# Key loads split into three parts and paced by the TensorE instruction stream, with the SP engine's transfer schedule rebuilt around it

A Trainium2 kernel in raw Bass, reviewed for correctness before it was run.

## The reference

~~~python
import numpy as np
import jax
import jax.numpy as jnp
def _softmax(x, axis=-1):
    return jax.nn.softmax(x, axis=axis)
def _gelu(x):
    return jax.nn.gelu(x, approximate=True)
def _silu(x):
    return jax.nn.silu(x)
def _sigmoid(x):
    return jax.nn.sigmoid(x)
def _layernorm(x, axis=-1, eps=1e-05):
    m = jnp.mean(x, axis=axis, keepdims=True)
    v = jnp.var(x, axis=axis, keepdims=True)
    return (x - m) / jnp.sqrt(v + eps)
def _scatter_add(tgt, idx, src, axis=0):
    return tgt.at[idx].add(src)
def _segment_sum(src, seg, n):
    return jax.ops.segment_sum(src, seg, n)
kernel_name = 'mk_rec_standalone_d1_rec_r8_ef249e'
def setup_inputs(seed: int=0):
    np.random.seed(seed)
    _w = jnp.asarray
    def _rec_inputs():
        import jax
        import jax.numpy as jnp
        _rk = jax.random.key(seed)
        r_q = -9.80646e-05 + 1.00041 * jax.random.normal(jax.random.fold_in(_rk, 1), (2048, 128), jnp.float32)
        r_k = -9.97791e-05 + 0.999858 * jax.random.normal(jax.random.fold_in(_rk, 2), (2048, 200, 128), jnp.float32)
        r_mask = jax.random.randint(jax.random.fold_in(_rk, 3), (2048, 200), 0, 2, jnp.int32)
        return (r_q, r_k, r_mask)
    r_q, r_k, r_mask = _rec_inputs()
    def _L0_rec_setup():
        import jax, jax.numpy as jnp
        import numpy as np
        B, L, D, H = (512, 200, 128, 64)
        NEG = -1000000000.0
        key = jax.random.key(seed)
        ks = jax.random.split(key, 6)
        q = jax.random.normal(ks[0], (B, D), dtype=jnp.float32)
        k = jax.random.normal(ks[1], (B, L, D), dtype=jnp.float32)
        mask = jax.random.randint(ks[2], (B, L), 0, 2, dtype=jnp.int32)
        W1 = jax.random.normal(ks[3], (4 * D, H), dtype=jnp.float32) * (1.0 / np.sqrt(4 * D))
        b1 = jnp.zeros((H,), dtype=jnp.float32)
        alpha = jnp.full((1,), 0.25, dtype=jnp.float32)
        W2 = jax.random.normal(ks[4], (H, 1), dtype=jnp.float32) * (1.0 / np.sqrt(H))
        b2 = jnp.zeros((1,), dtype=jnp.float32)
        return {'q': q, 'k': k, 'mask': mask, 'W1': W1, 'b1': b1, 'alpha': alpha, 'W2': W2, 'b2': b2}
    _L0_rec_all = _L0_rec_setup()
    _L0_rec_in = {k: v for k, v in _L0_rec_all.items() if k in ('W1', 'b1', 'alpha', 'W2', 'b2')}
    del _L0_rec_all
    return {'r_q': r_q, 'r_k': r_k, 'r_mask': r_mask, 'L0_rec_W1': _L0_rec_in['W1'], 'L0_rec_b1': _L0_rec_in['b1'], 'L0_rec_alpha': _L0_rec_in['alpha'], 'L0_rec_W2': _L0_rec_in['W2'], 'L0_rec_b2': _L0_rec_in['b2']}
def reference(r_q, r_k, r_mask, L0_rec_W1, L0_rec_b1, L0_rec_alpha, L0_rec_W2, L0_rec_b2):
    import jax
    import jax.numpy as jnp
    def _L0_rec_ref(q, k, mask, W1, b1, alpha, W2, b2):
        import jax, jax.numpy as jnp
        import numpy as np
        B, L, D, H = (512, 200, 128, 64)
        NEG = -1000000000.0
        qe = jnp.broadcast_to(q[:, None, :], k.shape)
        feat = jnp.concatenate([qe, k, qe - k, qe * k], axis=-1)
        h = feat @ W1 + b1
        h = jnp.where(h >= 0, h, alpha[0] * h)
        a = (h @ W2 + b2)[..., 0]
        a = jnp.where(mask == 0, jnp.float32(NEG), a)
        w = jax.nn.softmax(a, axis=-1)
        return jnp.einsum('bl,bld->bd', w, k)
    y = _L0_rec_ref(r_q, r_k, r_mask, L0_rec_W1, L0_rec_b1, L0_rec_alpha, L0_rec_W2, L0_rec_b2)
    return y
_drawn_inputs = setup_inputs
def setup_inputs(seed=0):
    import zlib
    import numpy as np
    out = dict(_drawn_inputs(seed))
    spreads = {'L0_rec_b1': (0.0, 0.275)}
    factors = {}
    for name, (base, spread) in spreads.items():
        noise = np.random.default_rng([zlib.crc32(name.encode()), seed]).standard_normal(out[name].shape)
        drawn = base * np.exp(spread * noise) if base else spread * noise
        out[name] = jnp.asarray(drawn.astype(out[name].dtype))
    for name, factor in factors.items():
        out[name] = (out[name] * factor).astype(out[name].dtype)
    return out
~~~

## The kernel before

This version passed the check below.

~~~python
from contextlib import ExitStack
import concourse.bass as bass
from concourse import mybir
F32 = mybir.dt.float32
I32 = mybir.dt.int32
ALU = mybir.AluOpType
ACT = mybir.ActivationFunctionType
AX_X = mybir.AxisListType.X
P = 128
B, L, D, H = 2048, 200, 128, 64
SUB = 16
KP = P // SUB
J = L // KP
TILES = B // SUB
GT = 4
GROUPS = TILES // GT
SLOTS = 10
LAG = 6
AHEAD = SLOTS - LAG - 1
STEPS = TILES + LAG + 2
QUADS = 4
QP = P // QUADS
HALF_Q = QP // 2
BQ = SUB // QUADS
CD = D // QP
HALVES = 2
PAIRS = 4
TBUF = 3
CUTS = [0, 6, 12, 18, J]
HEAD_J = 12
HSETS = 3
NEG = -1000000000.0
def ge(eng, sem, value):
    if value > 0:
        eng.wait_ge(sem, value)
def attention_pooling(nc, r_q, r_k, r_mask, W1, b1, alpha, W2, b2, out):
    k_tiles = r_k.rearrange("(n b) (i j) d -> n (b i) (j d)", b=SUB, i=KP)
    mask_rows = r_mask.rearrange("(g s c w) l -> g c s w l", s=GT, c=QUADS, w=BQ)
    out_rows = out.rearrange("(g s c w) d -> g c s w d", s=GT, c=QUADS, w=BQ)
    q_rows = r_q.rearrange("(t y a w) d -> a y t (w d)", y=QP, a=QUADS, w=BQ)
    w1_rows = W1.rearrange("(f x) h -> x f h", x=QP)
    probs_dram = nc.dram_tensor("probs_scratch", [2, P, L], F32, kind="Internal").ap()
    probs_tiles = probs_dram.rearrange("x (c h s w) (i j) -> x h s c (w i) j", c=QUADS, h=2, s=GT, i=KP)[:, 0]
    with ExitStack() as ctx:
        def sb(name, shape, dt=F32):
            return ctx.enter_context(nc.sbuf_tensor(name, shape, dt))
        def ps(name, shape):
            return ctx.enter_context(nc.psum_tensor(name, shape, F32))
        def sem(name):
            return ctx.enter_context(nc.semaphore(name))
        keys = sb("keys", [P, SLOTS, J * D])
        keysT = sb("keysT", [P, TBUF, J * P])
        weff = sb("weff", [P, 2, BQ, CD, H])
        act = sb("act", [P, HALVES, QUADS, L])
        masks = sb("masks", [P, 2, L], I32)
        logits = sb("logits", [P, L])
        expd = sb("expd", [P, 2, L])
        probs_k = sb("probs_k", [P, 2, GT, J])
        pool_w = sb("pool_w", [P, 2, J, SUB])
        parts = sb("parts", [P, GT, D])
        pooled = sb("pooled", [P, 2, D])
        neg_max = sb("neg_max", [P, 1])
        exp_sum = sb("exp_sum", [P, 2])
        inv_sum = sb("inv_sum", [P, 2])
        own_b = sb("own_b", [P, SUB])
        quad_b = sb("quad_b", [P, SUB])
        place = sb("place", [P, GT, P])
        neg = sb("neg", [P, L])
        nshift = sb("nshift", [P, GROUPS])
        qX = sb("qX", [P, TILES, BQ, CD])
        wq = sb("wq", [P, CD, H])
        wk = sb("wk", [P, CD, H])
        al = sb("al", [P, 1])
        al1 = sb("al1", [P, 1])
        sgn2 = sb("sgn2", [P, 1])
        sgn = sb("sgn", [P, 1])
        wp = sb("wp", [P, CD, H])
        b1s = sb("b1s", [P, 1])
        b1c = sb("b1c", [P, 1])
        b2c = sb("b2c", [P, 1])
        w2c = sb("w2c", [P, 1])
        w2win = sb("w2win", [P, 2 * HALF_Q - 2])
        biast = sb("biast", [P, TILES, HALVES, QUADS])
        hP = ps("hP", [P, 6, 512])
        scoreP = ps("scoreP", [P, 512])
        poolP = ps("poolP", [P, 512])
        keys_in = [sem(f"keys_in{x}") for x in range(SLOTS)]
        mask_in = [sem(f"mask_in{x}") for x in range(2)]
        q_in = sem("q_in")
        w1_in = sem("w1_in")
        params_in = sem("params_in")
        consts_base = sem("consts_base")
        consts_done = sem("consts_done")
        zeroed = sem("zeroed")
        fold = sem("fold")
        qx_done = sem("qx_done")
        bias_mm = sem("bias_mm")
        bias_done = sem("bias_done")
        shift_mm = sem("shift_mm")
        keysT_done = sem("keysT_done")
        weffq_done = sem("weffq_done")
        weff_done = sem("weff_done")
        main_done = sem("main_done")
        t_done = sem("t_done")
        act_done = sem("act_done")
        score_done = sem("score_done")
        logits_ready = sem("logits_ready")
        scores_read = sem("scores_read")
        max_done = sem("max_done")
        exp_done = sem("exp_done")
        inv_done = sem("inv_done")
        probs_out = sem("probs_out")
        probs_in = [sem(f"probs_in{x}") for x in range(2 * GT)]
        poolw_done = sem("poolw_done")
        part_done = sem("part_done")
        parts_done = sem("parts_done")
        pooled_done = sem("pooled_done")
        pooled_moved = sem("pooled_moved")
        out_done = [sem(f"out_done{x}") for x in range(2)]
        w1 = act[:].rearrange("p k a l -> p (k a l)")[:, 0:4 * CD * H].rearrange("p (f c h) -> p f c h", f=4, c=CD)
        bias = keysT[:, 2, 0:TILES * HALVES * QUADS].rearrange("p (n k a) -> p n k a", k=HALVES, a=QUADS)
        q_sb = keys[:, SLOTS - 1, 0:B // P * D]
        block = ctx.enter_context(nc.Block())
        @block.sync
        def _(sp):
            def load_keys(n):
                sp.dma_start(keys[:, n % SLOTS, :], k_tiles[n]).then_inc(keys_in[n % SLOTS], 16)
            def load_mask(g):
                for c in range(QUADS):
                    sp.dma_start(masks[QP * c:QP * c + HALF_Q, g % 2, :],
                                 mask_rows[g, c]).then_inc(mask_in[g % 2], 16)
            sp.dma_start(al[:], alpha.rearrange("(a b) -> a b", b=1).broadcast_to([P, 1])).then_inc(params_in, 16)
            sp.dma_start(b2c[:], b2.rearrange("(a b) -> a b", b=1).broadcast_to([P, 1])).then_inc(params_in, 16)
            for r in range(2):
                sp.dma_start(b1c[H * r:H * r + H, :], b1.rearrange("(a b) -> a b", b=1)).then_inc(params_in, 16)
                sp.dma_start(w2c[H * r:H * r + H, :], W2).then_inc(params_in, 16)
            for a in range(QUADS):
                sp.dma_start(q_sb[QP * a:QP * a + QP, :].rearrange("y (t e) -> y t e", e=BQ * D),
                             q_rows[a]).then_inc(q_in, 16)
            for a in range(QUADS):
                sp.dma_start(w1[QP * a:QP * a + QP].rearrange("x f c h -> x (f c) h"),
                             w1_rows).then_inc(w1_in, 16)
            load_keys(0)
            for n in range(1, SLOTS):
                if n == 3:
                    sp.wait_ge(zeroed, 1)
                    load_mask(0)
                    load_mask(1)
                if n == SLOTS - 1:
                    sp.wait_ge(qx_done, 1)
                load_keys(n)
            for n in range(STEPS):
                if SLOTS <= n + AHEAD < TILES:
                    sp.wait_ge(part_done, n + AHEAD - SLOTS + 1)
                    load_keys(n + AHEAD)
                g = n // GT - 1
                if n % GT == 1 and 0 <= g < GROUPS - 2:
                    sp.wait_ge(scores_read, g + 1)
                    load_mask(g + 2)
                if n % GT == 0 and 0 <= g < GROUPS:
                    sp.wait_ge(exp_done, g + 1)
                    ge(sp, poolw_done, (g - 1) * GT)
                    sp.dma_start(probs_dram[g % 2], expd[:, g % 2, :]).then_inc(probs_out, 16)
                    sp.wait_ge(probs_out, (g + 1) * 16)
                    for t in range(GT):
                        sp.dma_start(probs_k[:, g % 2, t, :], probs_tiles[g % 2, t]
                                     ).then_inc(probs_in[GT * (g % 2) + t], 16)
                m = n - 1 - LAG
                if m % GT == GT - 1 and 0 <= m < TILES:
                    g = m // GT
                    sp.wait_ge(pooled_moved, g + 1)
                    for c in range(QUADS):
                        sp.dma_start(out_rows[g, c], pooled[QP * c:QP * c + HALF_Q, g % 2, :]
                                     ).then_inc(out_done[g % 2], 16)
            for x in range(2):
                sp.wait_ge(out_done[x], 16 * QUADS * (GROUPS // 2))
        @block.gpsimd
        def _(pool):
            g_ = nc.gpsimd
            def weights(n):
                ge(pool, weff_done, n)
                ge(pool, main_done, PAIRS * (n - 1))
                g_.tensor_tensor(weff[:, n % 2, :, :, :], qX[:, n, :, :].unsqueeze(3).broadcast_to([P, BQ, CD, H]),
                                 wp[:].unsqueeze(1).broadcast_to([P, BQ, CD, H]), ALU.mult
                                 ).then_inc(weffq_done, 1)
                pool.wait_ge(weffq_done, n + 1)
                g_.tensor_tensor(weff[:, n % 2, :, :, :], weff[:, n % 2, :, :, :],
                                 wk[:].unsqueeze(1).broadcast_to([P, BQ, CD, H]), ALU.add
                                 ).then_inc(weff_done, 1)
            g_.memset(own_b[:], 1.0).then_inc(consts_base, 1)
            g_.memset(quad_b[:], 0.0).then_inc(consts_base, 1)
            g_.memset(place[:], 0.0).then_inc(consts_base, 1)
            pool.wait_ge(fold, 7)
            pool.wait_ge(qx_done, 1)
            weights(0)
            pool.wait_ge(consts_base, 3)
            g_.affine_select(out=own_b[:], in_=own_b[:], compare_op=ALU.is_ge, fill=0.0, base=0,
                             pattern=[[-KP, SUB]], channel_multiplier=1).then_inc(consts_base, 1)
            pool.wait_ge(consts_base, 4)
            g_.affine_select(out=own_b[:], in_=own_b[:], compare_op=ALU.is_ge, fill=0.0, base=KP - 1,
                             pattern=[[KP, SUB]], channel_multiplier=-1).then_inc(consts_base, 1)
            for c in range(QUADS):
                pool.wait_ge(consts_base, 5 + c)
                g_.affine_select(out=quad_b[:], in_=quad_b[:], compare_op=ALU.not_equal, fill=1.0,
                                 base=-QP * c, pattern=[[-1, SUB]], channel_multiplier=1
                                 ).then_inc(consts_base, 1)
            pool.wait_ge(consts_base, 5 + QUADS)
            for t in range(GT):
                g_.tensor_copy(place[:, t, :].rearrange("p (c z) -> p c z", c=QUADS)[:, :, BQ * t:BQ * t + BQ],
                               quad_b[:].rearrange("p (c w) -> p c w", c=QUADS)).then_inc(consts_done, 1)
            for n in range(STEPS):
                if n + 1 < TILES:
                    weights(n + 1)
                m = n + 1 - LAG
                if 0 <= m < TILES:
                    g, t = m // GT, m % GT
                    pool.wait_ge(probs_in[GT * (g % 2) + t], (g // 2 + 1) * 16)
                    ge(pool, part_done, m - 1)
                    g_.tensor_tensor(pool_w[:, m % 2, :, :],
                                     probs_k[:, g % 2, t, :].unsqueeze(2).broadcast_to([P, J, SUB]),
                                     own_b[:].unsqueeze(1).broadcast_to([P, J, SUB]), ALU.mult
                                     ).then_inc(poolw_done, 1)
        @block.scalar
        def _(act_e):
            a_ = nc.scalar
            def scale_pair(p):
                if not 0 <= p < PAIRS * TILES:
                    return
                n, k, pair = p // PAIRS, p // 2 % 2, p % 2
                act_e.wait_ge(main_done, p + 1)
                if pair == 0:
                    ge(act_e, score_done, HALVES * (n - 1) + k + 1)
                for a in (2 * pair, 2 * pair + 1):
                    a_.activation(act[:, k, a, :], hP[:, 2 * (p % HSETS) + a % 2, 0:L], ACT.Identity,
                                  bias=biast[:, n, k, a:a + 1], scale=al[:]).then_inc(t_done, 1)
            def fill(g):
                a_.activation(logits[:], neg[:], ACT.Identity, bias=nshift[:, g:g + 1]).then_inc(logits_ready, 1)
            a_.preload_act_table(ACT.Exp)
            act_e.wait_ge(bias_done, QUADS + 1)
            for n in range(STEPS):
                m = n - 1 - LAG
                if 0 <= m < TILES:
                    act_e.wait_ge(part_done, m + 1)
                    ge(act_e, pooled_done, m // GT)
                    a_.activation(parts[:, m % GT, :], poolP[:, 0:D], ACT.Copy).then_inc(parts_done, 1)
                scale_pair(PAIRS * n - 1)
                scale_pair(PAIRS * n)
                if n == 0:
                    act_e.wait_ge(fold, 11)
                    fill(0)
                g = n // GT - 1
                if n % GT == 0 and 0 <= g < GROUPS:
                    act_e.wait_ge(max_done, g + 1)
                    ge(act_e, probs_out, (g - 1) * 16)
                    ge(act_e, inv_done, g - 1)
                    a_.activation(expd[:, g % 2, :], logits[:], ACT.Exp, bias=neg_max[:],
                                  accum_out=exp_sum[:, g % 2:g % 2 + 1]).then_inc(exp_done, 1)
                    if g + 1 < GROUPS:
                        act_e.wait_ge(exp_done, g + 1)
                        fill(g + 1)
                if m % GT == GT - 1 and 0 <= m < TILES:
                    g = m // GT
                    act_e.wait_ge(pooled_done, g + 1)
                    act_e.wait_ge(inv_done, g + 1)
                    ge(act_e, out_done[g % 2], g // 2 * 16 * QUADS)
                    a_.activation(pooled[:, g % 2, :], poolP[:, D:2 * D], ACT.Copy,
                                  scale=inv_sum[:, g % 2:g % 2 + 1]).then_inc(pooled_moved, 1)
                scale_pair(PAIRS * n + 1)
                scale_pair(PAIRS * n + 2)
        @block.vector
        def _(dve):
            v_ = nc.vector
            def transpose_piece(n, piece):
                if n >= TILES:
                    return
                if piece == 0:
                    dve.wait_ge(keys_in[n % SLOTS], (n // SLOTS + 1) * 16)
                    ge(dve, main_done, PAIRS * (n + 1 - TBUF))
                j0, j1 = CUTS[piece:piece + 2]
                v_.transpose(keysT[:, n % TBUF, j0 * D:j1 * D], keys[:, n % SLOTS, j0 * D:j1 * D]).then_inc(keysT_done, 1)
            def activate(p):
                if not 0 <= p < PAIRS * TILES:
                    return
                k, pair = p // 2 % 2, p % 2
                dve.wait_ge(t_done, 2 * p + 2)
                bank = 2 * (p % HSETS)
                v_.tensor_tensor(act[:, k, 2 * pair:2 * pair + 2, :], hP[:, bank:bank + 2, 0:L],
                                 act[:, k, 2 * pair:2 * pair + 2, :], ALU.max).then_inc(act_done, 1)
            def mask_scores(g):
                dve.wait_ge(score_done, HALVES * GT * (g + 1))
                dve.wait_ge(logits_ready, g + 1)
                dve.wait_ge(mask_in[g % 2], (g // 2 + 1) * (16 * QUADS))
                v_.copy_predicated(logits[:].rearrange("p (i j) -> p i j", i=KP),
                                   masks[:, g % 2, :].rearrange("p (i j) -> p i j", i=KP),
                                   scoreP[:, 0:L].rearrange("p (j i) -> p i j", i=KP)
                                   ).then_inc(scores_read, 1)
                dve.wait_ge(scores_read, g + 1)
                ge(dve, exp_done, g)
                v_.tensor_reduce(neg_max[:], logits[:], AX_X, ALU.max, negate=True).then_inc(max_done, 1)
            v_.memset(masks[:].rearrange("p a l -> p (a l)"), 0).then_inc(zeroed, 1)
            v_.memset(scoreP[:], 0.0)
            v_.memset(poolP[:], 0.0)
            v_.memset(w2win[:], 0.0).then_inc(zeroed, 1)
            v_.memset(neg[:], NEG).then_inc(zeroed, 1)
            dve.wait_ge(q_in, 16 * QUADS)
            v_.transpose(qX[:].rearrange("p (t y) w c -> p t (w c) y", y=QP), q_sb).then_inc(qx_done, 1)
            dve.wait_ge(w1_in, 16 * QUADS)
            dve.wait_ge(params_in, 6 * 16)
            v_.tensor_scalar(sgn2[:], al[:], 1.0, 2.0, ALU.is_le, ALU.mult).then_inc(fold, 1)
            v_.tensor_tensor(wq[:], w1[:, 0, :, :], w1[:, 2, :, :], ALU.add).then_inc(fold, 1)
            v_.tensor_tensor(wk[:], w1[:, 1, :, :], w1[:, 2, :, :], ALU.subtract).then_inc(fold, 1)
            dve.wait_ge(fold, 1)
            v_.tensor_scalar(sgn[:], sgn2[:], 1.0, None, ALU.subtract).then_inc(fold, 1)
            dve.wait_ge(fold, 4)
            v_.tensor_scalar(wk[:], wk[:], sgn[:], None, ALU.mult).then_inc(fold, 1)
            v_.tensor_scalar(wp[:], w1[:, 3, :, :], sgn[:], None, ALU.mult).then_inc(fold, 1)
            v_.tensor_scalar(wq[:], wq[:], sgn[:], None, ALU.mult).then_inc(fold, 1)
            v_.tensor_scalar(b1s[:], b1c[:], sgn[:], None, ALU.mult).then_inc(fold, 1)
            v_.tensor_scalar(al1[:], al[:], 1.0, None, ALU.subtract).then_inc(fold, 1)
            dve.wait_ge(zeroed, 2)
            for r in range(2):
                mm = v_.tensor_scalar(w2win[H * r:H * r + H, HALF_Q - 2 + r:HALF_Q - 1 + r], w2c[H * r:H * r + H, :],
                                      sgn[H * r:H * r + H, :], None, ALU.mult)
            mm.then_inc(fold, 1)
            for piece in range(2):
                transpose_piece(0, piece)
            dve.wait_ge(bias_mm, 1)
            dve.wait_ge(fold, 9)
            for a in range(QUADS):
                v_.tensor_scalar(bias[:, :, :, a], hP[:, a, 0:TILES * HALVES].rearrange("p (n k) -> p n k", k=HALVES),
                                 b1s[:], None, ALU.add).then_inc(bias_done, 1)
            dve.wait_ge(bias_done, QUADS)
            v_.tensor_scalar(biast[:], bias[:], al1[:], None, ALU.mult).then_inc(bias_done, 1)
            for piece in range(2, 4):
                transpose_piece(0, piece)
            dve.wait_ge(shift_mm, 1)
            v_.tensor_scalar(nshift[:], scoreP[:, 0:GROUPS], b2c[:], -1.0, ALU.add, ALU.mult).then_inc(fold, 1)
            for piece in range(2):
                transpose_piece(1, piece)
            for n in range(STEPS):
                g = n // GT - 1
                group = n % GT == 0 and 0 <= g < GROUPS
                transpose_piece(n + 1, 2)
                activate(PAIRS * n - 1)
                transpose_piece(n + 1, 3)
                activate(PAIRS * n)
                if group:
                    mask_scores(g)
                transpose_piece(n + 2, 0)
                activate(PAIRS * n + 1)
                if group:
                    dve.wait_ge(exp_done, g + 1)
                    ge(dve, pooled_moved, g - 1)
                    v_.reciprocal(inv_sum[:, g % 2:g % 2 + 1], exp_sum[:, g % 2:g % 2 + 1]).then_inc(inv_done, 1)
                transpose_piece(n + 2, 1)
                activate(PAIRS * n + 2)
        @block.tensor
        def _(pe):
            t_ = nc.tensor
            def pair_block(p, c):
                n, k, pair = p // PAIRS, p // 2 % 2, p % 2
                kT = keysT[:, n % TBUF, :].rearrange("p (j c y) -> p j c y", j=J, c=CD)
                for a in (2 * pair, 2 * pair + 1):
                    for r in range(2):
                        w = 2 * k + r
                        mm = t_.matmul(hP[H * r:H * r + H, 2 * (p % HSETS) + a % 2, 0:L],
                                       weff[QP * a:QP * a + QP, n % 2, w, c, :],
                                       kT[QP * a:QP * a + QP, :, c, KP * w:KP * w + KP],
                                       start=(c == 0), stop=(c == CD - 1))
                return mm
            def first_layer(p):
                begins = p < PAIRS * TILES
                if begins:
                    if p % PAIRS == 0:
                        pe.wait_ge(keysT_done, (len(CUTS) - 1) * (p // PAIRS + 1))
                        pe.wait_ge(weff_done, p // PAIRS + 1)
                    ge(pe, act_done, p - HSETS + 1)
                for c in range(CD // 2):
                    if p > 0:
                        mm = pair_block(p - 1, c + CD // 2)
                        if c == CD // 2 - 1:
                            mm.then_inc(main_done, 1)
                    if begins:
                        pair_block(p, c)
            def second_layer(n, k):
                pe.wait_ge(act_done, PAIRS * n + 2 * k + 2)
                if n == 0 and k == 0:
                    pe.wait_ge(fold, 11)
                if n % GT == 0 and k == 0:
                    ge(pe, scores_read, n // GT)
                t = HALVES * (n % GT) + k
                for a in range(QUADS):
                    mm = t_.matmul(scoreP[QP * a:QP * a + HALF_Q, 0:L],
                                   w2win[:, HALF_Q - 2 - 2 * t:2 * HALF_Q - 2 - 2 * t],
                                   act[:, k, a, :], start=(t == 0), stop=(t == HALVES * GT - 1))
                mm.then_inc(score_done, 1)
            def pool_keys(m, j0, j1):
                if j0 == 0:
                    pe.wait_ge(poolw_done, m + 1)
                    ge(pe, parts_done, m)
                    ge(pe, pooled_moved, m // GT)
                for j in range(j0, j1):
                    c = j % QUADS
                    mm = t_.matmul(poolP[QP * c:QP * c + SUB, 0:D], pool_w[:, m % 2, j, :],
                                   keys[:, m % SLOTS, j * D:(j + 1) * D], start=(j < QUADS), stop=(j + QUADS >= J))
                if j1 == J:
                    mm.then_inc(part_done, 1)
            def add_parts(g):
                pe.wait_ge(consts_done, GT)
                pe.wait_ge(parts_done, GT * (g + 1))
                for t in range(GT):
                    mm = t_.matmul(poolP[:, D:2 * D], place[:, t, :], parts[:, t, :], start=(t == 0),
                                   stop=(t == GT - 1))
                mm.then_inc(pooled_done, 1)
            pe.wait_ge(fold, 7)
            pe.wait_ge(qx_done, 1)
            q_cols = qX[:].rearrange("p n (k r) c -> p r c n k", r=2)
            for c in range(CD):
                for a in range(QUADS):
                    for r in range(2):
                        mm = t_.matmul(hP[H * r:H * r + H, a, 0:TILES * HALVES], wq[QP * a:QP * a + QP, c, :],
                                       q_cols[QP * a:QP * a + QP, r, c], start=(c == 0), stop=(c == CD - 1))
            mm.then_inc(bias_mm, 1)
            pe.wait_ge(fold, 10)
            pe.wait_ge(bias_done, QUADS)
            by_group = bias[:].rearrange("p (g s) k a -> p s k a g", s=GT)
            for s in range(GT):
                for k in range(HALVES):
                    t = HALVES * s + k
                    for a in range(QUADS):
                        mm = t_.matmul(scoreP[QP * a:QP * a + HALF_Q, 0:GROUPS],
                                       w2win[:, HALF_Q - 2 - 2 * t:2 * HALF_Q - 2 - 2 * t], by_group[:, s, k, a, :],
                                       start=(t == 0), stop=(t == HALVES * GT - 1))
            mm.then_inc(shift_mm, 1)
            for n in range(STEPS):
                m = n - LAG
                late = n > LAG and m % GT == 0
                if n < TILES:
                    first_layer(PAIRS * n)
                    first_layer(PAIRS * n + 1)
                if n == TILES:
                    first_layer(PAIRS * n)
                if late and m <= TILES:
                    add_parts(m // GT - 1)
                if 0 <= m < TILES and not late:
                    pool_keys(m, 0, HEAD_J)
                if 0 <= n - 1 < TILES:
                    second_layer(n - 1, 1)
                if n < TILES:
                    first_layer(PAIRS * n + 2)
                    first_layer(PAIRS * n + 3)
                if 0 <= m < TILES:
                    pool_keys(m, 0 if late else HEAD_J, J)
                if n < TILES:
                    second_layer(n, 0)
_INS = ["r_q", "r_k", "r_mask", "L0_rec_W1", "L0_rec_b1", "L0_rec_alpha", "L0_rec_W2", "L0_rec_b2"]
def kernel(**inputs):
    import numpy as np
    import concourse.bacc as bacc
    from concourse.bass_utils import run_bass_kernel_spmd
    nc = bacc.Bacc("TRN2", target_bir_lowering=False, num_devices=1)
    arrays, args = {}, []
    for name in _INS:
        a = np.ascontiguousarray(inputs[name])
        arrays[f"in_{name}"] = a
        args.append(nc.dram_tensor(f"in_{name}", a.shape, mybir.dt.from_np(a.dtype), kind="ExternalInput").ap())
    args.append(nc.dram_tensor("out_rows", (B, D), F32, kind="ExternalOutput").ap())
    attention_pooling(nc, *args)
    r = run_bass_kernel_spmd(nc, [arrays], core_ids=[0])
    return r.results[0]["out_rows"]
~~~

## The change

Each key tile is now loaded in three column parts, so DVE can start transposing before the whole tile has landed, and the first part of a slot can be refilled once the head of the pooling matmuls has read it. The PE program is generated first and records in `begun` where it crosses 256-instruction blocks. At those points it increments `block_begun`, and SP uses the increments to place key loads, mask loads, probability round trips and output stores. Key semaphores become four lanes by three parts, and a static schedule keeps the loads about three tiles ahead.

~~~diff
--- before.py
+++ after.py
@@ -1,4 +1,5 @@
+import math
 from contextlib import ExitStack
 import concourse.bass as bass
 from concourse import mybir
 F32 = mybir.dt.float32
@@ -26,10 +27,17 @@
 HALVES = 2
 PAIRS = 4
 TBUF = 3
 CUTS = [0, 6, 12, 18, J]
+PIECES = len(CUTS) - 1
+LOAD_CUT = [0, 9, 18, J]
+LOADS = len(LOAD_CUT) - 1
+LANES = 4
 HEAD_J = 12
 HSETS = 3
+BLOCK = 256
+BLOCK_AT = 65
+STEP_LEN = 392
 NEG = -1000000000.0
 def ge(eng, sem, value):
     if value > 0:
         eng.wait_ge(sem, value)
@@ -83,9 +91,11 @@
         biast = sb("biast", [P, TILES, HALVES, QUADS])
         hP = ps("hP", [P, 6, 512])
         scoreP = ps("scoreP", [P, 512])
         poolP = ps("poolP", [P, 512])
-        keys_in = [sem(f"keys_in{x}") for x in range(SLOTS)]
+        keys_in = [[sem(f"keys_in{y}_{x}") for x in range(LOADS)] for y in range(LANES)]
+        block_begun = sem("block_begun")
+        head_done = sem("head_done")
         mask_in = [sem(f"mask_in{x}") for x in range(2)]
         q_in = sem("q_in")
         w1_in = sem("w1_in")
         params_in = sem("params_in")
@@ -119,13 +129,142 @@
         out_done = [sem(f"out_done{x}") for x in range(2)]
         w1 = act[:].rearrange("p k a l -> p (k a l)")[:, 0:4 * CD * H].rearrange("p (f c h) -> p f c h", f=4, c=CD)
         bias = keysT[:, 2, 0:TILES * HALVES * QUADS].rearrange("p (n k a) -> p n k a", k=HALVES, a=QUADS)
         q_sb = keys[:, SLOTS - 1, 0:B // P * D]
+        begun = []
         block = ctx.enter_context(nc.Block())
+        @block.tensor
+        def _(pe):
+            t_ = nc.tensor
+            waits, sent, blocks, step = 0, BLOCK_AT, 0, (0, 0)
+            def wait(sem, value):
+                nonlocal waits
+                if value > 0:
+                    pe.wait_ge(sem, value)
+                    waits += 1
+            def matmul(*args, **flags):
+                nonlocal waits, sent
+                sent += waits // 2 + 4
+                waits = 0
+                return t_.matmul(*args, **flags)
+            def in_new_block():
+                nonlocal blocks
+                new = sent // BLOCK > blocks
+                blocks = sent // BLOCK
+                if new and SLOTS - AHEAD <= step[0] < TILES:
+                    begun.append(step[0] + (sent - step[1]) / STEP_LEN)
+                    return True
+                return False
+            def pair_block(p, c):
+                n, k, pair = p // PAIRS, p // 2 % 2, p % 2
+                kT = keysT[:, n % TBUF, :].rearrange("p (j c y) -> p j c y", j=J, c=CD)
+                for a in (2 * pair, 2 * pair + 1):
+                    for r in range(2):
+                        w = 2 * k + r
+                        mm = matmul(hP[H * r:H * r + H, 2 * (p % HSETS) + a % 2, 0:L],
+                                       weff[QP * a:QP * a + QP, n % 2, w, c, :],
+                                       kT[QP * a:QP * a + QP, :, c, KP * w:KP * w + KP],
+                                       start=(c == 0), stop=(c == CD - 1))
+                        if r == 0 and a % 2 == 0 and in_new_block():
+                            mm.then_inc(block_begun, 1)
+                return mm
+            def first_layer(p):
+                begins = p < PAIRS * TILES
+                if begins:
+                    if p % PAIRS == 0:
+                        wait(keysT_done, PIECES * (p // PAIRS + 1))
+                        wait(weff_done, p // PAIRS + 1)
+                    wait(act_done, p - HSETS + 1)
+                for c in range(CD // 2):
+                    if p > 0:
+                        mm = pair_block(p - 1, c + CD // 2)
+                        if c == CD // 2 - 1:
+                            mm.then_inc(main_done, 1)
+                    if begins:
+                        pair_block(p, c)
+            def second_layer(n, k):
+                wait(act_done, PAIRS * n + 2 * k + 2)
+                if n == 0 and k == 0:
+                    wait(fold, 11)
+                if n % GT == 0 and k == 0:
+                    wait(scores_read, n // GT)
+                t = HALVES * (n % GT) + k
+                for a in range(QUADS):
+                    mm = matmul(scoreP[QP * a:QP * a + HALF_Q, 0:L],
+                                   w2win[:, HALF_Q - 2 - 2 * t:2 * HALF_Q - 2 - 2 * t],
+                                   act[:, k, a, :], start=(t == 0), stop=(t == HALVES * GT - 1))
+                    if a == 0 and in_new_block():
+                        mm.then_inc(block_begun, 1)
+                mm.then_inc(score_done, 1)
+            def pool_keys(m, j0, j1):
+                if j0 == 0:
+                    wait(poolw_done, m + 1)
+                    wait(parts_done, m)
+                    wait(pooled_moved, m // GT)
+                for j in range(j0, j1):
+                    c = j % QUADS
+                    mm = matmul(poolP[QP * c:QP * c + SUB, 0:D], pool_w[:, m % 2, j, :],
+                                   keys[:, m % SLOTS, j * D:(j + 1) * D], start=(j < QUADS), stop=(j + QUADS >= J))
+                    if c == 1 and in_new_block():
+                        mm.then_inc(block_begun, 1)
+                mm.then_inc(part_done if j1 == J else head_done, 1)
+            def add_parts(g):
+                wait(consts_done, GT)
+                wait(parts_done, GT * (g + 1))
+                for t in range(GT):
+                    mm = matmul(poolP[:, D:2 * D], place[:, t, :], parts[:, t, :], start=(t == 0),
+                                   stop=(t == GT - 1))
+                mm.then_inc(pooled_done, 1)
+            wait(fold, 7)
+            wait(qx_done, 1)
+            q_cols = qX[:].rearrange("p n (k r) c -> p r c n k", r=2)
+            for c in range(CD):
+                for a in range(QUADS):
+                    for r in range(2):
+                        mm = matmul(hP[H * r:H * r + H, a, 0:TILES * HALVES], wq[QP * a:QP * a + QP, c, :],
+                                       q_cols[QP * a:QP * a + QP, r, c], start=(c == 0), stop=(c == CD - 1))
+            mm.then_inc(bias_mm, 1)
+            wait(fold, 10)
+            wait(bias_done, QUADS)
+            by_group = bias[:].rearrange("p (g s) k a -> p s k a g", s=GT)
+            for s in range(GT):
+                for k in range(HALVES):
+                    t = HALVES * s + k
+                    for a in range(QUADS):
+                        mm = matmul(scoreP[QP * a:QP * a + HALF_Q, 0:GROUPS],
+                                       w2win[:, HALF_Q - 2 - 2 * t:2 * HALF_Q - 2 - 2 * t], by_group[:, s, k, a, :],
+                                       start=(t == 0), stop=(t == HALVES * GT - 1))
+            mm.then_inc(shift_mm, 1)
+            for n in range(STEPS):
+                step = (n, sent)
+                m = n - LAG
+                late = n > LAG and m % GT == 0
+                if n < TILES:
+                    first_layer(PAIRS * n)
+                    first_layer(PAIRS * n + 1)
+                if n == TILES:
+                    first_layer(PAIRS * n)
+                if late and m <= TILES:
+                    add_parts(m // GT - 1)
+                if 0 <= m < TILES and not late:
+                    pool_keys(m, 0, HEAD_J)
+                if 0 <= n - 1 < TILES:
+                    second_layer(n - 1, 1)
+                if n < TILES:
+                    first_layer(PAIRS * n + 2)
+                    first_layer(PAIRS * n + 3)
+                if 0 <= m < TILES:
+                    pool_keys(m, 0 if late else HEAD_J, J)
+                if n < TILES:
+                    second_layer(n, 0)
         @block.sync
         def _(sp):
+            def load_part(n, x):
+                at = slice(LOAD_CUT[x] * D, LOAD_CUT[x + 1] * D)
+                sp.dma_start(keys[:, n % SLOTS, at], k_tiles[n][:, at]).then_inc(keys_in[n % LANES][x], 16)
             def load_keys(n):
-                sp.dma_start(keys[:, n % SLOTS, :], k_tiles[n]).then_inc(keys_in[n % SLOTS], 16)
+                for x in range(LOADS):
+                    load_part(n, x)
             def load_mask(g):
                 for c in range(QUADS):
                     sp.dma_start(masks[QP * c:QP * c + HALF_Q, g % 2, :],
                                  mask_rows[g, c]).then_inc(mask_in[g % 2], 16)
@@ -141,38 +280,74 @@
                 sp.dma_start(w1[QP * a:QP * a + QP].rearrange("x f c h -> x (f c) h"),
                              w1_rows).then_inc(w1_in, 16)
             load_keys(0)
             for n in range(1, SLOTS):
+                if n > 2:
+                    for x in range(LOADS):
+                        sp.wait_ge(keys_in[(n - 2) % LANES][x], ((n - 2) // LANES + 1) * 16)
                 if n == 3:
                     sp.wait_ge(zeroed, 1)
                     load_mask(0)
                     load_mask(1)
                 if n == SLOTS - 1:
                     sp.wait_ge(qx_done, 1)
                 load_keys(n)
-            for n in range(STEPS):
-                if SLOTS <= n + AHEAD < TILES:
-                    sp.wait_ge(part_done, n + AHEAD - SLOTS + 1)
-                    load_keys(n + AHEAD)
-                g = n // GT - 1
-                if n % GT == 1 and 0 <= g < GROUPS - 2:
-                    sp.wait_ge(scores_read, g + 1)
-                    load_mask(g + 2)
-                if n % GT == 0 and 0 <= g < GROUPS:
-                    sp.wait_ge(exp_done, g + 1)
-                    ge(sp, poolw_done, (g - 1) * GT)
-                    sp.dma_start(probs_dram[g % 2], expd[:, g % 2, :]).then_inc(probs_out, 16)
-                    sp.wait_ge(probs_out, (g + 1) * 16)
-                    for t in range(GT):
-                        sp.dma_start(probs_k[:, g % 2, t, :], probs_tiles[g % 2, t]
-                                     ).then_inc(probs_in[GT * (g % 2) + t], 16)
-                m = n - 1 - LAG
-                if m % GT == GT - 1 and 0 <= m < TILES:
-                    g = m // GT
-                    sp.wait_ge(pooled_moved, g + 1)
-                    for c in range(QUADS):
-                        sp.dma_start(out_rows[g, c], pooled[QP * c:QP * c + HALF_Q, g % 2, :]
-                                     ).then_inc(out_done[g % 2], 16)
+            def first_at(place):
+                return sum(at < place for at in begun)
+            def write_probs(g):
+                sp.wait_ge(exp_done, g + 1)
+                ge(sp, poolw_done, (g - 1) * GT)
+                sp.dma_start(probs_dram[g % 2], expd[:, g % 2, :]).then_inc(probs_out, 16)
+            def read_probs(g):
+                sp.wait_ge(probs_out, (g + 1) * 16)
+                for t in range(GT):
+                    sp.dma_start(probs_k[:, g % 2, t, :], probs_tiles[g % 2, t]
+                                 ).then_inc(probs_in[GT * (g % 2) + t], 16)
+            def write_out(g):
+                sp.wait_ge(pooled_moved, g + 1)
+                for c in range(QUADS):
+                    sp.dma_start(out_rows[g, c], pooled[QP * c:QP * c + HALF_Q, g % 2, :]
+                                 ).then_inc(out_done[g % 2], 16)
+            write_at = [first_at(GT * (g + 1) + 0.5) for g in range(GROUPS)]
+            mask_at = [first_at(GT * (g + 1) + 2.0) for g in range(GROUPS)]
+            out_at = [first_at(GT * (g + 1) + LAG + 0.7) for g in range(GROUPS)]
+            last = len(begun)
+            part = SLOTS * LOADS
+            for b, at in enumerate(begun):
+                sp.wait_ge(block_begun, b + 1)
+                for g in range(GROUPS):
+                    if write_at[g] == b:
+                        write_probs(g)
+                for y in range(LOADS):
+                    n, x = part // LOADS, part % LOADS
+                    m = n - SLOTS
+                    many = (math.floor(at) + AHEAD + 1) * LOADS - part > LOADS
+                    early = x == 0 and m % GT > 0
+                    free_at = m + LAG + 0.45 if early else m + LAG + 0.96
+                    if n >= TILES or at < free_at or (y == LOADS - 1 and not many):
+                        break
+                    if early:
+                        sp.wait_ge(head_done, m - m // GT)
+                    else:
+                        sp.wait_ge(part_done, m + 1)
+                    load_part(n, x)
+                    part += 1
+                for g in range(GROUPS):
+                    if write_at[g] == b:
+                        read_probs(g)
+                    if mask_at[g] == b and g + 2 < GROUPS:
+                        sp.wait_ge(scores_read, g + 1)
+                        load_mask(g + 2)
+                    if out_at[g] == b:
+                        write_out(g)
+            assert part == TILES * LOADS
+            for g in range(GROUPS):
+                if write_at[g] == last:
+                    write_probs(g)
+                    read_probs(g)
+            for g in range(GROUPS):
+                if out_at[g] == last:
+                    write_out(g)
             for x in range(2):
                 sp.wait_ge(out_done[x], 16 * QUADS * (GROUPS // 2))
         @block.gpsimd
         def _(pool):
@@ -272,10 +447,12 @@
             v_ = nc.vector
             def transpose_piece(n, piece):
                 if n >= TILES:
                     return
+                for x in range(LOADS):
+                    if LOAD_CUT[x] < CUTS[piece + 1] and CUTS[piece] < LOAD_CUT[x + 1]:
+                        dve.wait_ge(keys_in[n % LANES][x], (n // LANES + 1) * 16)
                 if piece == 0:
-                    dve.wait_ge(keys_in[n % SLOTS], (n // SLOTS + 1) * 16)
                     ge(dve, main_done, PAIRS * (n + 1 - TBUF))
                 j0, j1 = CUTS[piece:piece + 2]
                 v_.transpose(keysT[:, n % TBUF, j0 * D:j1 * D], keys[:, n % SLOTS, j0 * D:j1 * D]).then_inc(keysT_done, 1)
             def activate(p):
@@ -353,107 +530,8 @@
                     ge(dve, pooled_moved, g - 1)
                     v_.reciprocal(inv_sum[:, g % 2:g % 2 + 1], exp_sum[:, g % 2:g % 2 + 1]).then_inc(inv_done, 1)
                 transpose_piece(n + 2, 1)
                 activate(PAIRS * n + 2)
-        @block.tensor
-        def _(pe):
-            t_ = nc.tensor
-            def pair_block(p, c):
-                n, k, pair = p // PAIRS, p // 2 % 2, p % 2
-                kT = keysT[:, n % TBUF, :].rearrange("p (j c y) -> p j c y", j=J, c=CD)
-                for a in (2 * pair, 2 * pair + 1):
-                    for r in range(2):
-                        w = 2 * k + r
-                        mm = t_.matmul(hP[H * r:H * r + H, 2 * (p % HSETS) + a % 2, 0:L],
-                                       weff[QP * a:QP * a + QP, n % 2, w, c, :],
-                                       kT[QP * a:QP * a + QP, :, c, KP * w:KP * w + KP],
-                                       start=(c == 0), stop=(c == CD - 1))
-                return mm
-            def first_layer(p):
-                begins = p < PAIRS * TILES
-                if begins:
-                    if p % PAIRS == 0:
-                        pe.wait_ge(keysT_done, (len(CUTS) - 1) * (p // PAIRS + 1))
-                        pe.wait_ge(weff_done, p // PAIRS + 1)
-                    ge(pe, act_done, p - HSETS + 1)
-                for c in range(CD // 2):
-                    if p > 0:
-                        mm = pair_block(p - 1, c + CD // 2)
-                        if c == CD // 2 - 1:
-                            mm.then_inc(main_done, 1)
-                    if begins:
-                        pair_block(p, c)
-            def second_layer(n, k):
-                pe.wait_ge(act_done, PAIRS * n + 2 * k + 2)
-                if n == 0 and k == 0:
-                    pe.wait_ge(fold, 11)
-                if n % GT == 0 and k == 0:
-                    ge(pe, scores_read, n // GT)
-                t = HALVES * (n % GT) + k
-                for a in range(QUADS):
-                    mm = t_.matmul(scoreP[QP * a:QP * a + HALF_Q, 0:L],
-                                   w2win[:, HALF_Q - 2 - 2 * t:2 * HALF_Q - 2 - 2 * t],
-                                   act[:, k, a, :], start=(t == 0), stop=(t == HALVES * GT - 1))
-                mm.then_inc(score_done, 1)
-            def pool_keys(m, j0, j1):
-                if j0 == 0:
-                    pe.wait_ge(poolw_done, m + 1)
-                    ge(pe, parts_done, m)
-                    ge(pe, pooled_moved, m // GT)
-                for j in range(j0, j1):
-                    c = j % QUADS
-                    mm = t_.matmul(poolP[QP * c:QP * c + SUB, 0:D], pool_w[:, m % 2, j, :],
-                                   keys[:, m % SLOTS, j * D:(j + 1) * D], start=(j < QUADS), stop=(j + QUADS >= J))
-                if j1 == J:
-                    mm.then_inc(part_done, 1)
-            def add_parts(g):
-                pe.wait_ge(consts_done, GT)
-                pe.wait_ge(parts_done, GT * (g + 1))
-                for t in range(GT):
-                    mm = t_.matmul(poolP[:, D:2 * D], place[:, t, :], parts[:, t, :], start=(t == 0),
-                                   stop=(t == GT - 1))
-                mm.then_inc(pooled_done, 1)
-            pe.wait_ge(fold, 7)
-            pe.wait_ge(qx_done, 1)
-            q_cols = qX[:].rearrange("p n (k r) c -> p r c n k", r=2)
-            for c in range(CD):
-                for a in range(QUADS):
-                    for r in range(2):
-                        mm = t_.matmul(hP[H * r:H * r + H, a, 0:TILES * HALVES], wq[QP * a:QP * a + QP, c, :],
-                                       q_cols[QP * a:QP * a + QP, r, c], start=(c == 0), stop=(c == CD - 1))
-            mm.then_inc(bias_mm, 1)
-            pe.wait_ge(fold, 10)
-            pe.wait_ge(bias_done, QUADS)
-            by_group = bias[:].rearrange("p (g s) k a -> p s k a g", s=GT)
-            for s in range(GT):
-                for k in range(HALVES):
-                    t = HALVES * s + k
-                    for a in range(QUADS):
-                        mm = t_.matmul(scoreP[QP * a:QP * a + HALF_Q, 0:GROUPS],
-                                       w2win[:, HALF_Q - 2 - 2 * t:2 * HALF_Q - 2 - 2 * t], by_group[:, s, k, a, :],
-                                       start=(t == 0), stop=(t == HALVES * GT - 1))
-            mm.then_inc(shift_mm, 1)
-            for n in range(STEPS):
-                m = n - LAG
-                late = n > LAG and m % GT == 0
-                if n < TILES:
-                    first_layer(PAIRS * n)
-                    first_layer(PAIRS * n + 1)
-                if n == TILES:
-                    first_layer(PAIRS * n)
-                if late and m <= TILES:
-                    add_parts(m // GT - 1)
-                if 0 <= m < TILES and not late:
-                    pool_keys(m, 0, HEAD_J)
-                if 0 <= n - 1 < TILES:
-                    second_layer(n - 1, 1)
-                if n < TILES:
-                    first_layer(PAIRS * n + 2)
-                    first_layer(PAIRS * n + 3)
-                if 0 <= m < TILES:
-                    pool_keys(m, 0 if late else HEAD_J, J)
-                if n < TILES:
-                    second_layer(n, 0)
 _INS = ["r_q", "r_k", "r_mask", "L0_rec_W1", "L0_rec_b1", "L0_rec_alpha", "L0_rec_W2", "L0_rec_b2"]
 def kernel(**inputs):
     import numpy as np
     import concourse.bacc as bacc
~~~

## The check

The check is the build for the chip, then a run in the instruction-level simulator with its race detector on. The run must end, and the outputs must be finite and agree with the reference within bounds. The ways it can end:

A. it passes
B. a data race: two accesses to the same memory (SBUF, PSUM or DRAM) that nothing orders, a PSUM bank conflict among them
C. a semaphore race: a wait that different increments can meet, or an increment or clear that is not ordered with a wait and can change what the wait sees
D. deadlock or hang: instructions wait on each other for ever, whether the build finds the cycle, the simulator stops, or the run times out
E. NaN or inf turns up in an output or on the way
F. wrong values: finite, but they differ from the reference by more than the check allows
G. a read of memory that was never written or still holds another tile's data, or an access out of bounds
H. the build refuses the kernel: no space, an operand or instruction that the hardware rules do not allow, or a check of the builder such as low-precision accumulation
I. the chip stops the program with an error

## The review, before the run

**Least trusted: where SP's new schedule starts.** SP now does all steady-state work inside `for b, at in enumerate(begun)`, and each trip opens with `sp.wait_ge(block_begun, b + 1)`. PE increments `block_begun` only under `SLOTS - AHEAD <= step[0] < TILES`. AHEAD = 10 - 6 - 1 = 3, so the first increment comes in PE step 7 or later.

Group 0's probabilities go through this loop too. `write_at[0] = first_at(4.5)` counts entries of `begun` below 4.5. All entries are at least 7, so it is 0. `write_probs(0)` and `read_probs(0)` therefore run in trip b = 0, after `block_begun >= 1`.

The consumers need them earlier:
- Pool at n = 5 has m = n + 1 - LAG = 0 and executes `pool.wait_ge(probs_in[0], 16)`. Only `read_probs(0)` raises that semaphore for the first time.
- PE at n = 6 has m = 0 and `late` false, so it calls `pool_keys(0, 0, HEAD_J)`, which executes `wait(poolw_done, 1)`.
- PE issues in program order, so it cannot reach any step 7 matmul before that wait passes.

The cycle is SP on `block_begun >= 1`, PE on `poolw_done >= 1`, Pool on `probs_in[0] >= 16`, and back to SP. No other code issues group 0's transfers; the `last` loops run only after all trips. The old SP loop did this at n = 4, gated on `exp_done` without any PE step 7 signal.

**Key semaphore lanes.** In steady state, tile n = m + 10 is loaded after PE passed the `keysT_done` wait of step m + 6 = n - 4. DVE has then already waited on the previous use of the lane, so this is safe. In the prologue, `if n > 2` waits for tiles 1 to 7 but never for tile 0. Tile 4 shares `keys_in[0][x]` with tile 0, so DVE's wait for 16 has two possible incrementers unless completion of tile 1 is taken to imply tile 0. The Trainium skill's DMA page says completion is not FIFO per issuing engine in general, though its strongly ordered semaphore writes cover this case when both transfers use all 16 engines. This is a second suspicion.

**`head_done` count.** Tile 0 also increments it, so after the head of tile m the count is m + 1 - m // 4. SP waits for `m - m // GT`, one short. The short wait is covered: an early load needs `at >= m + LAG + 0.45`. The last eligible head matmul (j = 9) sits near 170/392 = 0.434, and the next eligible one, in `second_layer`, near 182/392 = 0.464. So `block_begun` already orders the load after the head. The loaded part is j < 9, inside the head's j < 12.

**Load pacing, were the first trip reached.** There are about 1.53 blocks per step at two parts each, and `many` allows a third. Tile T is complete by the first block of step T - 2, before DVE's in-order transposes can stall PE. The assertion `part == TILES * LOADS` holds.

**Transpose waits.** Pieces [0,6), [6,12), [12,18), [18,25) wait on parts 0; 0 and 1; 1; 2. This is right.

**Increments.** `block_begun` is attached only to matmuls that carry no other increment: r = 0, a = 0 or c = 1, never the last of a group. `part_done` still counts one per tile.

**Masks, outputs and probability buffers.** `load_mask(g + 2)` still waits for `scores_read`, `write_out` for `pooled_moved`, and `write_probs` for `exp_done` and `poolw_done`. None of these races.

**Numerics, shapes and space.** The matmul order, operands and start flags match the old PE block, SBUF and PSUM tensors are unchanged, and only four semaphores are added.

The run should stop with SP, PE and Pool each waiting. The main alternative is the detector objecting earlier to the lane shared by tiles 0 and 4.

A 4%, B 2%, C 11%, D 79%, E 0.5%, F 0.5%, G 1%, H 1.5%, I 0.5%

Forecast: D

## The result

The version deadlocked.

~~~text
DeadlockException: Deadlock detected!
simulate(): machine quiescent with 44 timeline(s) still parked — deadlock:
  core 0 I-14238: parked on SemWait { wait: SyncWait { sync_type: semaphore, id: 112, ant_name: Some("block_begun"), wait_mode: sem_ge_imm, wait_value: Some(1), wait_reg: None }, receive_overhead_ns: 0 }
  core 0 I-15762: parked on SemWait { wait: SyncWait { sync_type: semaphore, id: 140, ant_name: Some("probs_in0"), wait_mode: sem_ge_imm, wait_value: Some(16), wait_reg: None }, receive_overhead_ns: 35 }
  core 0 I-15764: parked on DeviceAcquire { device: Engine { engine: Pool, component: WAIT_STAGE }, role: OTHER, parts: DeviceParts { mask: 65535, mode: 0 } }
  core 0 I-16845: parked on SemWait { wait: SyncWait { sync_type: semaphore, id: 130, ant_name: Some("main_done"), wait_mode: sem_ge_imm, wait_value: Some(26), wait_reg: None }, receive_overhead_ns: 8 }
  core 0 I-16846: parked on DeviceAcquire { device: Engine { engine: Activation, component: WAIT_STAGE }, role: OTHER, parts: DeviceParts { mask: 65535, mode: 0 } }
  core 0 I-16848: parked on DeviceAcquire { device: Engine { engine: Activation, component: WAIT_STAGE }, role: OTHER, parts: DeviceParts { mask: 65535, mode: 0 } }
  core 0 I-19410: parked on SemWait { wait: SyncWait { sync_type: semaphore, id: 131, ant_name: Some("t_done"), wait_mode: sem_ge_imm, wait_value: Some(52), wait_reg: None }, receive_overhead_ns: 7 }
  core 0 I-19412: parked on DeviceAcquire { device: Engine { engine: DVE, component: WAIT_STAGE }, role: OTHER, parts: DeviceParts { mask: 65535, mode: 0 } }
  core 0 I-623: parked on DeviceAcquire { device: Engine { engine: PE, component: WAIT_STAGE }, role: OTHER, parts: DeviceParts { mask: 65535, mode: 0 } }
  core 0 I-623: parked on SemWait { wait: SyncWait { sync_type: semaphore, id: 148, ant_name: Some("poolw_done"), wait_mode: sem_ge_imm, wait_value: Some(1), wait_reg: None }, receive_overhead_ns: 29 }
  core 0 I-624: parked on DeviceAcquire { device: Engine { engine: PE, component: WAIT_STAGE }, role: OTHER, parts: DeviceParts { mask: 65535, mode: 0 } }
  core 0 I-625: parked on DeviceAcquire { device: Engine { engine: PE, component: WAIT_STAGE }, role: OTHER, parts: DeviceParts { mask: 65535, mode: 0 } }
  core 0 I-626: parked on DeviceAcquire { device: Engine { engine: PE, component: WAIT_STAGE }, role: OTHER, parts: DeviceParts { mask: 65535, mode: 0 } }
  core 0 I-627: parked on DeviceAcquire { device: Engine { engine: PE, component: WAIT_STAGE }, role: OTHER, parts: DeviceParts { mask: 65535, mode: 0 } }
[cut]
~~~

## The repair

A later version passed the same check. Against the failing version:

~~~diff
--- before.py
+++ after.py
@@ -150,7 +150,7 @@
                 nonlocal blocks
                 new = sent // BLOCK > blocks
                 blocks = sent // BLOCK
-                if new and SLOTS - AHEAD <= step[0] < TILES:
+                if new and GT <= step[0] < TILES:
                     begun.append(step[0] + (sent - step[1]) / STEP_LEN)
                     return True
                 return False
@@ -326,7 +326,7 @@
                     if n >= TILES or at < free_at or (y == LOADS - 1 and not many):
                         break
                     if early:
-                        sp.wait_ge(head_done, m - m // GT)
+                        sp.wait_ge(head_done, m + 1 - m // GT)
                     else:
                         sp.wait_ge(part_done, m + 1)
                     load_part(n, x)
~~~

## Which parts matter

Each of these was run through the same check:

- only the part of the repair at lines 153 to 153 (from `if new and SLOTS - AHEAD <= step[0] < TILES:`) of the failing version: passed the check
- only the part of the repair at lines 329 to 329 (from `sp.wait_ge(head_done, m - m // GT)`) of the failing version: deadlocked, as before

## Why

**The fault.** All of SP's steady-state work now sits inside `for b, at in enumerate(begun)`. Each trip opens with `sp.wait_ge(block_begun, b + 1)`. PE raises `block_begun`, and appends to `begun`, only under this condition:

`if new and SLOTS - AHEAD <= step[0] < TILES:`

AHEAD is 10 - 6 - 1 = 3, so the bound is 7 and nothing is recorded before PE step 7. Seven suits the key refills, since the old loop also began them at n + AHEAD = SLOTS. The same loop, however, also carries group 0's probability round trip, which is needed sooner.

`write_at[0] = first_at(4.5)` counts the entries of `begun` below 4.5. There are none, so it is 0. `write_probs(0)` and `read_probs(0)` therefore fall in trip b = 0, after the wait for `block_begun` >= 1.

**The circle, in code order.**
- Pool at n = 5 issues `weights(6)`, then has m = n + 1 - LAG = 0 and waits for `probs_in[0]` >= 16. Only `read_probs(0)` on SP raises it for the first time. The `tensor_tensor` that raises `poolw_done` follows that wait.
- PE at step 6 has m = 0 and `late` false. After `first_layer(24)` and `first_layer(25)` it enters `pool_keys(0, 0, HEAD_J)`, which waits for `poolw_done` >= 1. Every step 7 matmul comes after that wait in PE's stream.
- SP in trip 0 waits for `block_begun` >= 1, which only a step 7 or later matmul raises. `read_probs(0)` follows that wait.

**The message.** It shows these three waits: `block_begun` at 1, `probs_in0` at 16 and `poolw_done` at 1. The other engines fit. After `first_layer(25)`, `main_done` stands at 25, because each call finishes pair p - 1. The Activation entry waits for 26, which is `scale_pair(25)`. The wait for `t_done` at 52 is `activate(25)`, since 2 * 25 + 2 = 52. Both are victims of PE's stop.

**The repair.** Line 153 lowers the bound to `GT <= step[0]`, that is, step 4. Counting `sent` from its start of 65, PE begins step 4 near 1432, step 5 near 1722 and step 6 near 2011. The boundary at 1536 then falls in step 4 (about 4.27) and the one at 1792 in step 5 (about 5.18). `write_at[0]` becomes 1, and its increment is attached to a step 5 matmul, ahead of the `poolw_done` wait in step 6.

`exp_done` for group 0 needs scores that PE finishes in step 4, so that wait can be met. The added early trips load no keys, because `free_at` for tile 10 is 0 + 6 + 0.96.

This removes the circle rather than hiding it. Line 153 alone passed the check.

**The other line.** Changing `m - m // GT` to `m + 1 - m // GT` alone deadlocked as before, and line 153 alone passed, so it has no part in this failure. It makes the count exact: after the head of tile m, `head_done` is m + 1 - m // GT. The version with line 153 alone keeps the shorter wait and passed. That agrees with the review's arithmetic that `block_begun` already orders those loads after the head matmuls.

**Not settled.** The list of parked timelines is cut, and no semaphore's current value is printed. Whether the shorter `head_done` wait would stay covered under other block positions was not run.

## On a chip

The same program would hang on a chip. The three waits are in the instruction streams themselves, and the Trainium skill's page "Debugging Trainium Hangs" names an unsatisfiable set of semaphore waits as a cause of kernel hangs. No chip run is shown.

## The review in hindsight

The review was right, in both letter and place. The deciding step was to give the new guard a number: "AHEAD = 10 - 6 - 1 = 3, so the first increment comes in PE step 7 or later". It then evaluated `first_at(4.5)` as 0 and followed group 0 to Pool at n = 5 and PE at n = 6. The three waits it listed all appear in the tool's message, beside the two of the engines stopped behind PE.

Its second suspicion, tiles 0 and 4 sharing a key lane, did not bear out in the check: the repair leaves that code alone and the repaired version passes. The review had itself noted that strongly ordered semaphore writes cover the case when both transfers use all 16 engines.

It also found the `head_done` wait one short and judged it covered. The part of the repair without that line passed, which agrees.

## What to carry to other kernels

When one engine's work is re-timed to signals from another engine's instruction stream, find the first signal that is ever sent and the first piece of work that hangs on it. Check that this work is not itself needed by an instruction placed before that signal. A start bound chosen for one kind of transfer (here the key refills, step 7) must be checked against every other transfer moved into the same loop (here group 0's probabilities, needed by step 6). Steady-state reasoning does not cover this; the first group has to be traced with numbers.
